# A change to a kernel

A Trainium2 kernel in raw Bass. Each change is traced through the code before it is run; then its result is given, and at the end why.

## The inputs

The reference program's inputs, by name, type and shape:

~~~text
dense_ctx: float32 [1024, 16]
ids: int32 [1024, 39]
tbl_0: float32 [125000, 16]
tbl_1: float32 [1000, 16]
tbl_2: float32 [1250, 16]
tbl_3: float32 [1000, 16]
tbl_4: float32 [1000, 16]
tbl_5: float32 [1000, 16]
tbl_6: float32 [125000, 16]
tbl_7: float32 [1000, 16]
tbl_8: float32 [125000, 16]
tbl_9: float32 [1250, 16]
tbl_10: float32 [12500, 16]
tbl_11: float32 [1000, 16]
tbl_12: float32 [12500, 16]
tbl_13: float32 [125000, 16]
tbl_14: float32 [125000, 16]
tbl_15: float32 [1250, 16]
tbl_16: float32 [1000, 16]
tbl_17: float32 [12500, 16]
tbl_18: float32 [1250, 16]
tbl_19: float32 [12500, 16]
tbl_20: float32 [12500, 16]
tbl_21: float32 [1000, 16]
tbl_22: float32 [1000, 16]
tbl_23: float32 [1250, 16]
tbl_24: float32 [1000, 16]
tbl_25: float32 [1000, 16]
tbl_26: float32 [1000, 16]
tbl_27: float32 [1000, 16]
tbl_28: float32 [1000, 16]
tbl_29: float32 [12500, 16]
tbl_30: float32 [125000, 16]
tbl_31: float32 [1000, 16]
tbl_32: float32 [125000, 16]
tbl_33: float32 [125000, 16]
tbl_34: float32 [1000, 16]
tbl_35: float32 [12500, 16]
tbl_36: float32 [1250, 16]
tbl_37: float32 [125000, 16]
tbl_38: float32 [125000, 16]
W_top1: float32 [272, 512]
b_top1: float32 [512]
W_top2: float32 [512, 256]
b_top2: float32 [256]
W_top3: float32 [256, 1]
L0_rec_w0: float32 [39, 39, 128]
L0_rec_w1: float32 [39, 64, 128]
L0_rec_w2: float32 [39, 64, 128]
L0_rec_b0: float32 [128]
L0_rec_b1: float32 [128]
L0_rec_b2: float32 [128]
~~~

## The kernel

This version passes the check below.

~~~python
from contextlib import ExitStack
import concourse.bass as bass
from concourse import mybir
P = 128
F32 = mybir.dt.float32
F32R = mybir.dt.float32r
I32 = mybir.dt.int32
ALU = mybir.AluOpType
ACT = mybir.ActivationFunctionType
AX = mybir.AxisListType
BATCH, FIELDS, DIM = 1024, 39, 16
SIZE = 128
HALF = SIZE // 2
DENSE, TOP1, TOP2 = 16, 512, 256
BT = P
NBT = BATCH // BT
DT = 4
COLS = DT * BT
TPB = DIM // DT
TILES = NBT * TPB
DELTAS = FIELDS // 2 + 1
REP0 = 3
ROWS0 = REP0 * FIELDS
CH0 = -(-DELTAS // REP0)
R, C = 8, 16
NI = -(-FIELDS // R)
NJ = HALF // C
CHK = NI * NJ
PAIR = 2
GROUPS = (-(-CH0 // PAIR), CHK // PAIR, CHK // PAIR)
PLACE0 = (0, GROUPS[0], GROUPS[0] + GROUPS[1])
PER_STEP = sum(GROUPS)
SPLIT = (1, 3, 5, 7)
NSPLIT = len(SPLIT)
LO_LAG = 2
RING = 4
PARTS = 2
T_SLOTS = 4
A_SLOTS = 4
assert PER_STEP % RING == 0 and NSPLIT % PARTS == 0 and CHK % PAIR == 0 and NJ % PAIR == 0
WHOLE_CHUNKS = [c for c in range(CHK) if c // PAIR not in SPLIT]
SPLIT_CHUNKS = [c for c in range(CHK) if c // PAIR in SPLIT]
def chunks_of(layer, g):
    return range(PAIR * g, min(PAIR * g + PAIR, CH0 if layer == 0 else CHK))
def is_split(layer, g):
    return layer > 0 and g in SPLIT
def slot_of(layer, g):
    return (PLACE0[layer] + g) % RING
def layers_of(step):
    return [(layer, step - layer) for layer in range(3) if 0 <= step - layer < TILES]
def number_groups():
    t = {k: {} for k in ("number", "split", "whole_held", "split_held", "part_held")}
    slots, parts, n = {}, [], 0
    for step in range(TILES + 2):
        for layer, _ in layers_of(step):
            for g in range(GROUPS[layer]):
                at, slot = (step, layer, g), slot_of(layer, g)
                t["number"][at], t["split"][at] = n, len(parts)
                if slot in slots:
                    kind, number = slots[slot]
                    t[kind][at] = number
                slots[slot] = ("whole_held", n)
                if is_split(layer, g):
                    if len(parts) >= PARTS:
                        t["part_held"][at] = parts[-PARTS]
                    slots[slot] = ("split_held", len(parts))
                    parts.append(n)
                n += 1
    return t
TABLE = number_groups()
GROWTH = {k: TPB * (2 * NSPLIT if k in ("split", "split_held") else PER_STEP) for k in TABLE}
for _k in TABLE:
    for _s, _l, _g in TABLE["number"]:
        if 2 * TPB <= _s < TPB * (NBT - 1):
            _now, _then = TABLE[_k].get((_s, _l, _g)), TABLE[_k].get((_s - TPB, _l, _g))
            assert _now == (None if _then is None else _then + GROWTH[_k])
def known(i):
    return type(i) is int
def tile_exists(i, j, lag):
    return not known(i) or 0 <= TPB * i + j - lag < TILES
def look_up(table, i, j, layer, g=0):
    if known(i):
        return TABLE[table].get((TPB * i + j, layer, g))
    first = TABLE[table].get((TPB + j, layer, g))
    return None if first is None else (i - 1) * GROWTH[table] + first
def turn(i, j, lag, slots):
    return i * (TPB // slots) + (j - lag) // slots
def build(nc, tables, ids, ident, w0a, w0b, w1, w2, w1s, w2s, biases, dense_t, wt1, wt1d, wt2, wt3, out):
    ctx = ExitStack()
    with ctx:
        def sb(name, shape, dt=F32):
            return ctx.enter_context(nc.sbuf_tensor(name, shape, dt))
        def pb(name, shape):
            return ctx.enter_context(nc.psum_tensor(name, shape, F32))
        def sem(name):
            return ctx.enter_context(nc.semaphore(name))
        id_sb = sb("id_sb", [P, P])
        w0_sb = sb("w0_sb", [ROWS0, CH0, SIZE])
        w1_sb = sb("w1_sb", [P, len(WHOLE_CHUNKS), SIZE])
        w2_sb = sb("w2_sb", [P, len(WHOLE_CHUNKS), SIZE])
        w_hi = sb("w_hi", [P, 2, len(SPLIT_CHUNKS), SIZE], F32R)
        w_lo = sb("w_lo", [P, 2, len(SPLIT_CHUNKS), SIZE], F32R)
        bias_sb = sb("bias_sb", [P, 9])
        dense_sb = sb("dense_sb", [DENSE, BATCH])
        wt1_sb = sb("wt1_sb", [P, 2, TOP1])
        wt1d_sb = sb("wt1d_sb", [DENSE, TOP1])
        wt2_sb = sb("wt2_sb", [P, TOP1 // P, TOP2])
        wt3_sb = sb("wt3_sb", [P, TOP2 // P])
        idx = sb("idx", [P, FIELDS], I32)
        gathered = sb("gathered", [P, FIELDS, DIM])
        emb = sb("emb", [P, DIM, ROWS0])
        x0 = sb("x0", [ROWS0, T_SLOTS, COLS])
        x0_rot = sb("x0_rot", [ROWS0, CH0, COLS])
        x0_spread = sb("x0_spread", [P, A_SLOTS, NI, COLS])
        x1 = sb("x1", [HALF, COLS])
        x2 = sb("x2", [P, COLS])
        x1_spread = sb("x1_spread", [P, NJ, COLS])
        x2_spread = sb("x2_spread", [P, 2, NJ, COLS])
        prod = sb("prod", [P, RING, PAIR, COLS])
        hi = sb("hi", [P, PARTS, PAIR, COLS], F32R)
        lo = sb("lo", [P, PARTS, PAIR, COLS], F32R)
        flat = prod[:].rearrange("p r c n -> p (r c n)")
        n_split = len(SPLIT_CHUNKS) * SIZE
        stage = flat[:, 0:2 * n_split].rearrange("p (l c n) -> p l c n", l=2, n=SIZE)
        w0b_sb = flat[0:ROWS0, 2 * n_split:2 * n_split + CH0 * SIZE].rearrange("p (c n) -> p c n", n=SIZE)
        direct = sb("direct", [P, 4, COLS])
        direct2 = sb("direct2", [P, 2, COLS])
        part = sb("part", [P, 2, BT, TPB])
        pooled = sb("pooled", [P, 2, BT])
        h1 = sb("h1", [P, TOP1 // P, BT])
        h2 = sb("h2", [P, TOP2 // P, BT])
        y = sb("y", [1, BATCH])
        z = [pb(f"z{layer}", [SIZE, COLS]) for layer in range(3)]
        turned = pb("turned", [P, 2, COLS])
        h1_ps = pb("h1_ps", [P, TOP1 // P, BT])
        h2_ps = pb("h2_ps", [P, TOP2 // P, BT])
        y_ps = pb("y_ps", [1, COLS])
        w0_landed = sem("w0_landed")
        w_landed = sem("w_landed")
        bias_landed = sem("bias_landed")
        id_landed = sem("id_landed")
        top_landed = sem("top_landed")
        stage_landed = sem("stage_landed")
        hi_weights = sem("hi_weights")
        w0_summed = sem("w0_summed")
        lo_weights = sem("lo_weights")
        idx_landed = sem("idx_landed")
        rows_free = sem("rows_free")
        ids_there = sem("ids_there")
        rows_gathered = sem("rows_gathered")
        emb_ready = sem("emb_ready")
        tile_turned = sem("tile_turned")
        x0_ready = sem("x0_ready")
        rot_landed = sem("rot_landed")
        spread_landed = [sem(f"spread_landed{s}") for s in range(A_SLOTS)]
        x1_spread_landed = sem("x1_spread_landed")
        x2_spread_landed = [sem(f"x2_spread_landed{s}") for s in range(2)]
        x0_saved = sem("x0_saved")
        x1_saved = sem("x1_saved")
        x2_saved = sem("x2_saved")
        group_made = sem("group_made")
        hi_made = sem("hi_made")
        lo_made = sem("lo_made")
        group_used = sem("group_used")
        z_done = [sem(f"z{layer}_done") for layer in range(3)]
        x1_ready = sem("x1_ready")
        x2_ready = sem("x2_ready")
        direct_ready = [sem(f"direct{layer}_ready") for layer in range(3)]
        direct_summed = sem("direct_summed")
        direct2_summed = sem("direct2_summed")
        pooled_ready = sem("pooled_ready")
        h1_done = sem("h1_done")
        h1_ready = sem("h1_ready")
        h2_done = sem("h2_done")
        h2_ready = sem("h2_ready")
        y_done = sem("y_done")
        y_ready = sem("y_ready")
        out_written = sem("out_written")
        x0_dram = nc.dram_tensor("x0_dram", (T_SLOTS, 2 * FIELDS, COLS), F32, kind="Internal")
        x1_dram = nc.dram_tensor("x1_dram", (2, HALF, COLS), F32, kind="Internal")
        x2_dram = nc.dram_tensor("x2_dram", (2, HALF, COLS), F32, kind="Internal")
        block = ctx.enter_context(nc.Block())
        @block.sync
        def _(sp):
            sp.dma_start(id_sb[:], ident).then_inc(id_landed, 16)
            sp.dma_start(bias_sb[:], biases).then_inc(bias_landed, 16)
            sp.dma_start(w0_sb[:], w0a).then_inc(w0_landed, 16)
            sp.dma_start(w0b_sb, w0b).then_inc(w0_landed, 16)
            sp.dma_start(stage[:, 0], w1s).then_inc(stage_landed, 16)
            sp.dma_start(stage[:, 1], w2s).then_inc(stage_landed, 16)
            sp.dma_start(w1_sb[:], w1).then_inc(w_landed, 16)
            sp.dma_start(w2_sb[:], w2).then_inc(w_landed, 16)
            for dst, src in ((dense_sb, dense_t), (wt1_sb, wt1), (wt1d_sb, wt1d), (wt2_sb, wt2), (wt3_sb, wt3)):
                sp.dma_start(dst[:], src).then_inc(top_landed, 16)
            def save_x0(i, j, lag):
                slot = (j - lag) % T_SLOTS
                sp.wait_ge(x0_ready, TPB * i + j - lag + 1)
                sp.dma_start(x0_dram[slot], x0[0:2 * FIELDS, slot, :]).then_inc(x0_saved, 16)
            def rotate_x0(i, j, lag):
                slot = (j - lag) % T_SLOTS
                sp.wait_ge(x0_saved, 16 * (TPB * i + j - lag + 1))
                for r in range(REP0):
                    src = bass.AP(x0_dram, (slot * 2 * FIELDS + r) * COLS,
                                  [[COLS, FIELDS], [REP0 * COLS, CH0], [1, COLS]])
                    sp.dma_start(x0_rot[r * FIELDS:(r + 1) * FIELDS, :, :], src).then_inc(rot_landed, 16)
            def spread_x0(i, j, lag):
                slot = (j - lag) % T_SLOTS
                src = bass.AP(x0_dram, slot * 2 * FIELDS * COLS, [[0, C], [NI * COLS, R], [1, NI * COLS]])
                sp.dma_start(x0_spread[:, slot, :, :].rearrange("p i n -> p (i n)"),
                             src).then_inc(spread_landed[slot], 16)
            def save_half(i, j, lag, x, ready, dram, saved):
                sp.wait_ge(ready, TPB * i + j - lag + 1)
                sp.dma_start(dram[(j - lag) % 2], x).then_inc(saved, 16)
            def spread_half(i, j, lag, dram, saved, spread, landed):
                sp.wait_ge(saved, 16 * (TPB * i + j - lag + 1))
                src = bass.AP(dram, (j - lag) % 2 * HALF * COLS, [[NJ * COLS, C], [0, R], [1, NJ * COLS]])
                sp.dma_start(spread.rearrange("p j n -> p (j n)"), src).then_inc(landed, 16)
            def step(i, j):
                if tile_exists(i, j, -1):
                    save_x0(i, j, -1)
                if tile_exists(i, j, 0):
                    save_half(i, j, 0, x1[:], x1_ready, x1_dram, x1_saved)
                if tile_exists(i, j, -1):
                    rotate_x0(i, j, -1)
                    spread_x0(i, j, -1)
                if tile_exists(i, j, 1):
                    save_half(i, j, 1, x2[HALF:P], x2_ready, x2_dram, x2_saved)
                if tile_exists(i, j, 0):
                    spread_half(i, j, 0, x1_dram, x1_saved, x1_spread, x1_spread_landed)
                if tile_exists(i, j, 1):
                    spread_half(i, j, 1, x2_dram, x2_saved, x2_spread[:, (j - 1) % 2],
                                x2_spread_landed[(j - 1) % 2])
            save_x0(0, 0, 0)
            rotate_x0(0, 0, 0)
            spread_x0(0, 0, 0)
            for j in range(TPB):
                step(0, j)
            with sp.Fori(1, NBT - 1) as i:
                for j in range(TPB):
                    step(i, j)
            for j in range(TPB + 1):
                step(NBT - 1, j)
            sp.wait_ge(y_ready, NBT)
            sp.dma_start(out.rearrange("b o -> o b"), y[:]).then_inc(out_written, 16)
            sp.wait_ge(out_written, 16)
        @block.gpsimd
        def _(pool):
            def gather(b):
                if not known(b) or b > 0:
                    pool.wait_ge(emb_ready, REP0 * b)
                    pool.sem_inc(rows_free, 1)
                pool.dma_start(idx[:], ids[b]).then_inc(idx_landed, 16)
                pool.wait_ge(idx_landed, 16 * (b + 1))
                pool.sem_inc(ids_there, 1)
                for f in range(FIELDS):
                    pool.indirect_dma_start(gathered[:, f, :], None, tables[f],
                                            bass.IndirectOffsetOnAxis(idx[:, f:f + 1], 0)
                                            ).then_inc(rows_gathered, 16)
            gather(0)
            with pool.Fori(1, NBT) as b:
                gather(b)
        @block.tensor
        def _(pe):
            def turn_tile(i, j, lag):
                q, bank = (j - lag) % TPB, (j - lag) % 2
                pe.wait_ge(emb_ready, REP0 * (turn(i, j, lag, TPB) + 1))
                if tile_exists(i, j, lag + 2):
                    pe.wait_ge(x0_ready, TPB * i + j - lag - 1)
                for d in range(DT):
                    mm = nc.tensor.transpose(turned[0:ROWS0, bank, d * BT:(d + 1) * BT],
                                             emb[:, q * DT + d, :], id_sb[:])
                mm.then_inc(tile_turned, 1)
            def interact(i, j, layer):
                t = TPB * i + j - layer
                if tile_exists(i, j, layer + 1):
                    pe.wait_ge(direct_ready[layer], t)
                    if layer < 2:
                        pe.wait_ge((x1_ready, x2_ready)[layer], t)
                w, rows = (w0_sb, w1_sb, w2_sb)[layer], ROWS0 if layer == 0 else P
                for g in range(GROUPS[layer]):
                    if is_split(layer, g):
                        part = SPLIT.index(g) % PARTS
                        for c in chunks_of(layer, g):
                            k, n = c % PAIR, SPLIT_CHUNKS.index(c)
                            if k == 0:
                                pe.wait_ge(hi_made, look_up("split", i, j, layer, g) + 1)
                            nc.tensor.matmul(z[layer][:], w_lo[:, layer - 1, n, :], hi[:, part, k, :],
                                             start=False, stop=False)
                            nc.tensor.matmul(z[layer][:], w_hi[:, layer - 1, n, :], hi[:, part, k, :],
                                             start=False, stop=False)
                            if k == 0:
                                pe.wait_ge(lo_made, look_up("split", i, j, layer, g) + 1)
                            mm = nc.tensor.matmul(z[layer][:], w_hi[:, layer - 1, n, :], lo[:, part, k, :],
                                                  start=False, stop=False)
                    else:
                        pe.wait_ge(group_made, look_up("number", i, j, layer, g) + 1)
                        for c in chunks_of(layer, g):
                            n = c if layer == 0 else WHOLE_CHUNKS.index(c)
                            mm = nc.tensor.matmul(z[layer][:], w[0:rows, n, :], prod[0:rows, slot_of(layer, g), c % PAIR, :],
                                                  start=(c == 0), stop=(g == GROUPS[layer] - 1 and c == chunks_of(layer, g)[-1]))
                    mm.then_inc(group_used, 1)
                pe.wait_ge(group_used, look_up("number", i, j, layer) + GROUPS[layer])
                pe.sem_inc(z_done[layer], 1)
            def top1(b):
                pe.wait_ge(pooled_ready, 2 * (b + 1))
                if not known(b) or b > 0:
                    pe.wait_ge(h1_ready, 4 * b)
                for m in range(TOP1 // P):
                    for k in range(2):
                        nc.tensor.matmul(h1_ps[:, m, :], wt1_sb[:, k, m * P:(m + 1) * P], pooled[:, k, :],
                                         start=(k == 0), stop=False)
                    mm = nc.tensor.matmul(h1_ps[:, m, :], wt1d_sb[:, m * P:(m + 1) * P],
                                          dense_sb[:, bass.ds(b * BT, BT)], start=False, stop=True)
                mm.then_inc(h1_done, 1)
            def top2(b):
                pe.wait_ge(h1_ready, 4 * (b + 1))
                if not known(b) or b > 0:
                    pe.wait_ge(h2_ready, 2 * b)
                for m in range(TOP2 // P):
                    for k in range(TOP1 // P):
                        mm = nc.tensor.matmul(h2_ps[:, m, :], wt2_sb[:, k, m * P:(m + 1) * P], h1[:, k, :],
                                              start=(k == 0), stop=(k == TOP1 // P - 1))
                mm.then_inc(h2_done, 1)
            def top3(b):
                pe.wait_ge(h2_ready, 2 * (b + 1))
                if not known(b) or b > 0:
                    pe.wait_ge(y_ready, b)
                for k in range(TOP2 // P):
                    mm = nc.tensor.matmul(y_ps[:, 0:BT], wt3_sb[:, k:k + 1], h2[:, k, :],
                                          start=(k == 0), stop=(k == TOP2 // P - 1))
                mm.then_inc(y_done, 1)
            def step(i, j):
                top = (not known(i) or i > 0)
                if tile_exists(i, j, 0):
                    interact(i, j, 0)
                if tile_exists(i, j, -2):
                    turn_tile(i, j, -2)
                if tile_exists(i, j, 1):
                    interact(i, j, 1)
                if top and j == 3:
                    top3(i - 1)
                if top and j == 2:
                    top1(i - 1)
                if tile_exists(i, j, 2):
                    interact(i, j, 2)
                if top and j == 2:
                    top2(i - 1)
            pe.wait_ge(id_landed, 16)
            turn_tile(0, 0, 0)
            turn_tile(0, 1, 0)
            pe.wait_ge(w0_summed, 1)
            pe.wait_ge(lo_weights, 1)
            pe.wait_ge(w_landed, 32)
            pe.wait_ge(top_landed, 80)
            for j in range(TPB):
                step(0, j)
            with pe.Fori(1, NBT - 1) as i:
                for j in range(TPB):
                    step(i, j)
            for j in range(TPB + 2):
                if j < TPB:
                    step(NBT - 1, j)
                elif j == TPB:
                    interact(NBT - 1, j, 1)
                    interact(NBT - 1, j, 2)
                else:
                    interact(NBT - 1, j, 2)
            top1(NBT - 1)
            top2(NBT - 1)
            top3(NBT - 1)
        @block.vector
        def _(dve):
            def lo_part(i, j, layer, g):
                part = SPLIT.index(g) % PARTS
                dve.wait_ge(hi_made, look_up("split", i, j, layer, g) + 1)
                nc.vector.tensor_tensor(lo[:, part], prod[:, slot_of(layer, g)], hi[:, part],
                                        ALU.subtract).then_inc(lo_made, 1)
            def products(i, j, layer):
                lag = layer
                if layer == 0:
                    dve.wait_ge(rot_landed, 16 * REP0 * (TPB * i + j + 1))
                else:
                    a = (j - lag) % A_SLOTS
                    dve.wait_ge(spread_landed[a], 16 * (turn(i, j, lag, A_SLOTS) + 1))
                    if layer == 1:
                        dve.wait_ge(x1_spread_landed, 16 * (TPB * i + j - lag + 1))
                        spread = x1_spread
                    else:
                        dve.wait_ge(x2_spread_landed[(j - lag) % 2], 16 * (turn(i, j, lag, 2) + 1))
                        spread = x2_spread[:, (j - lag) % 2]
                for g in range(GROUPS[layer]):
                    whole, split = look_up("whole_held", i, j, layer, g), look_up("split_held", i, j, layer, g)
                    if whole is not None:
                        dve.wait_ge(group_used, whole + 1)
                    if split is not None:
                        dve.wait_ge(lo_made, split + 1)
                    c0, n = chunks_of(layer, g)[0], len(chunks_of(layer, g))
                    if layer == 0:
                        rows = ROWS0
                        left, right = x0[:, j % T_SLOTS:j % T_SLOTS + 1, :], x0_rot[:, c0:c0 + n, :]
                    else:
                        rows = P
                        left, right = x0_spread[:, a, c0 // NJ:c0 // NJ + 1, :], spread[:, c0 % NJ:c0 % NJ + n, :]
                    nc.vector.tensor_tensor(prod[0:rows, slot_of(layer, g), 0:n, :],
                                            left.to_broadcast([rows, n, COLS]), right,
                                            ALU.mult).then_inc(group_made, 1)
                    if is_split(layer, g - LO_LAG):
                        lo_part(i, j, layer, g - LO_LAG)
                    if layer == 1 and g == 4:
                        sums(i, j)
                for g in range(GROUPS[layer] - LO_LAG, GROUPS[layer]):
                    if is_split(layer, g):
                        lo_part(i, j, layer, g)
            def sum_direct(i, j):
                t = TPB * i + j - 2
                dve.wait_ge(direct_ready[0], t + 1)
                dve.wait_ge(direct_ready[1], t + 1)
                nc.vector.tensor_reduce(part[:, 0, :, (j - 2) % TPB],
                                        direct[:, (j - 2) % 4, :].rearrange("p (d b) -> p b d", d=DT),
                                        AX.X, ALU.add).then_inc(direct_summed, 1)
            def sum_direct2(i, j):
                t = TPB * i + j - 3
                dve.wait_ge(direct_ready[2], t + 1)
                nc.vector.tensor_reduce(part[:, 1, :, (j - 3) % TPB],
                                        direct2[:, (j - 3) % 2, :].rearrange("p (d b) -> p b d", d=DT),
                                        AX.X, ALU.add).then_inc(direct2_summed, 1)
            def pool_batch_tile(b, layer01):
                if layer01:
                    dve.wait_ge(direct_summed, TPB * (b + 1))
                else:
                    dve.wait_ge(direct2_summed, TPB * (b + 1))
                if not known(b) or b > 0:
                    dve.wait_ge(h1_done, b)
                k = 0 if layer01 else 1
                nc.vector.tensor_reduce(pooled[:, k, :], part[:, k, :, :],
                                        AX.X, ALU.add).then_inc(pooled_ready, 1)
            def sums(i, j):
                top = not known(i) or i > 0
                if tile_exists(i, j, 2):
                    sum_direct(i, j)
                    if j == 1 and top:
                        pool_batch_tile(i - 1, True)
                if tile_exists(i, j, 3):
                    sum_direct2(i, j)
                    if j == 2 and top:
                        pool_batch_tile(i - 1, False)
            def step(i, j):
                for layer in range(3):
                    if tile_exists(i, j, layer):
                        products(i, j, layer)
            dve.wait_ge(w0_landed, 32)
            nc.vector.tensor_tensor(w0_sb[:], w0_sb[:], w0b_sb, ALU.add).then_inc(w0_summed, 1)
            dve.wait_ge(hi_weights, 1)
            nc.vector.tensor_tensor(w_lo[:], stage, w_hi[:], ALU.subtract).then_inc(lo_weights, 1)
            dve.wait_ge(lo_weights, 1)
            for j in range(TPB):
                step(0, j)
            with dve.Fori(1, NBT - 1) as i:
                for j in range(TPB):
                    step(i, j)
            for j in range(TPB):
                step(NBT - 1, j)
            last = NBT - 1
            step(last, TPB)
            sum_direct(last, TPB + 1)
            step(last, TPB + 1)
            pool_batch_tile(last, True)
            sum_direct2(last, TPB + 1)
            sum_direct2(last, TPB + 2)
            pool_batch_tile(last, False)
        @block.scalar
        def _(act):
            def hi_part(i, j, layer, g):
                held = look_up("part_held", i, j, layer, g)
                act.wait_ge(group_made, look_up("number", i, j, layer, g) + 1)
                if held is not None:
                    act.wait_ge(group_used, held + 1)
                nc.scalar.copy(hi[:, SPLIT.index(g) % PARTS], prod[:, slot_of(layer, g)]).then_inc(hi_made, 1)
            def leave(i, j, layer):
                t, jt = TPB * i + j - layer, j - layer
                act.wait_ge(z_done[layer], t + 1)
                zl, b = z[layer], bias_sb[:, layer:layer + 1]
                if layer == 2:
                    nc.scalar.activation(direct2[:, jt % 2, :], zl[:], ACT.Relu,
                                         bias=b).then_inc(direct_ready[2], 1)
                    return
                on = slice(0, HALF) if layer == 0 else slice(HALF, P)
                stay = slice(HALF, P) if layer == 0 else slice(0, HALF)
                x, ready, saved = ((x1, x1_ready, x1_saved), (x2, x2_ready, x2_saved))[layer]
                if tile_exists(i, j, layer + 1):
                    act.wait_ge(saved, 16 * t)
                nc.scalar.activation(x[on, :], zl[on, :], ACT.Relu,
                                     bias=b[on, :]).then_inc(ready, 1)
                nc.scalar.activation(direct[stay, jt % 4, :], zl[stay, :], ACT.Relu,
                                     bias=b[stay, :]).then_inc(direct_ready[layer], 1)
            def order_rows(b):
                act.wait_ge(rows_gathered, 16 * FIELDS * (b + 1))
                if not known(b) or b > 0:
                    act.wait_ge(tile_turned, TPB * b)
                for r in range(REP0):
                    nc.scalar.copy(emb[:, :, r * FIELDS:(r + 1) * FIELDS],
                                   gathered[:].rearrange("p f d -> p d f")).then_inc(emb_ready, 1)
            def take_x0(i, j, lag):
                t = TPB * i + j - lag
                act.wait_ge(tile_turned, t + 1)
                nc.scalar.copy(x0[:, (j - lag) % T_SLOTS, :],
                               turned[0:ROWS0, (j - lag) % 2, :]).then_inc(x0_ready, 1)
            def relu_top(b, src, dst, chunks, done, ready, col, read, reads):
                act.wait_ge(done, b + 1)
                if not known(b) or b > 0:
                    act.wait_ge(read, reads * b)
                for m in range(chunks):
                    nc.scalar.activation(dst[:, m, :], src[:, m, :], ACT.Relu,
                                         bias=bias_sb[:, col + m:col + m + 1]).then_inc(ready, 1)
            def relu_top1(b):
                relu_top(b, h1_ps, h1, TOP1 // P, h1_done, h1_ready, 3, h2_done, 1)
            def relu_top2(b):
                relu_top(b, h2_ps, h2, TOP2 // P, h2_done, h2_ready, 3 + TOP1 // P, y_done, 1)
            def take_y(b):
                act.wait_ge(y_done, b + 1)
                nc.scalar.copy(y[:, bass.ds(b * BT, BT)], y_ps[:, 0:BT]).then_inc(y_ready, 1)
            def step(i, j):
                top = not known(i) or i > 0
                for layer in range(3):
                    for g in range(GROUPS[layer]):
                        if is_split(layer, g) and tile_exists(i, j, layer):
                            hi_part(i, j, layer, g)
                        place = PLACE0[layer] + g
                        if place == RING - 1:
                            if tile_exists(i, j, 3):
                                leave(i, j - 1, 2)
                            if top and j == 3:
                                relu_top2(i - 1)
                        if place == PLACE0[1] + RING - 1:
                            if tile_exists(i, j, 0):
                                leave(i, j, 0)
                            if tile_exists(i, j, -2):
                                take_x0(i, j, -2)
                            if j == 1 and (not known(i) or i < NBT - 1):
                                order_rows(i + 1)
                        if place == PLACE0[2] + RING - 1:
                            if tile_exists(i, j, 1):
                                leave(i, j, 1)
                            if top and j == 2:
                                relu_top1(i - 1)
                            if top and j == 3:
                                take_y(i - 1)
            act.wait_ge(stage_landed, 32)
            nc.scalar.copy(w_hi[:], stage).then_inc(hi_weights, 1)
            act.wait_ge(bias_landed, 16)
            order_rows(0)
            take_x0(0, 0, 0)
            take_x0(0, 1, 0)
            for j in range(TPB):
                step(0, j)
            with act.Fori(1, NBT - 1) as i:
                for j in range(TPB):
                    step(i, j)
            last = NBT - 1
            for j in range(TPB):
                step(last, j)
            step(last, TPB)
            step(last, TPB + 1)
            leave(last, TPB + 1, 2)
            relu_top1(last)
            relu_top2(last)
            take_y(last)
def kernel(**inputs):
    import numpy as np
    import concourse.bacc as bacc
    from concourse.bass_utils import run_bass_kernel_spmd
    given = {k: np.asarray(v) for k, v in inputs.items()}
    w0 = given["L0_rec_w0"]
    w0a = np.zeros((ROWS0, CH0, SIZE), w0.dtype)
    w0b = np.zeros((ROWS0, CH0, SIZE), w0.dtype)
    h = np.arange(FIELDS)
    for delta in range(DELTAS):
        rows, c = slice(delta % REP0 * FIELDS, (delta % REP0 + 1) * FIELDS), delta // REP0
        w0a[rows, c] = w0[h, (h + delta) % FIELDS]
        if delta:
            w0b[rows, c] = w0[(h + delta) % FIELDS, h]
    def spread_weights(w):
        padded = np.zeros((R * NI, HALF, SIZE), w.dtype)
        padded[:FIELDS] = w
        return padded.reshape(R, NI, C, NJ, SIZE).transpose(2, 0, 1, 3, 4).reshape(P, CHK, SIZE)
    def swap(w, axis):
        return np.concatenate([w.take(range(HALF, SIZE), axis), w.take(range(HALF), axis)], axis)
    def columns(v):
        return v.reshape(-1, P).T
    t1 = given["W_top1"]
    w1 = spread_weights(swap(given["L0_rec_w1"], 2))
    w2 = spread_weights(given["L0_rec_w2"])
    arrays = {
        "ids": given["ids"].reshape(NBT, BT, FIELDS),
        "ident": np.eye(P, dtype=np.float32),
        "w0a": w0a,
        "w0b": w0b,
        "w1": w1[:, WHOLE_CHUNKS],
        "w2": w2[:, WHOLE_CHUNKS],
        "w1s": w1[:, SPLIT_CHUNKS],
        "w2s": w2[:, SPLIT_CHUNKS],
        "biases": np.concatenate([columns(v) for v in (given["L0_rec_b0"], swap(given["L0_rec_b1"], 0),
                                                       given["L0_rec_b2"], given["b_top1"], given["b_top2"])], 1),
        "dense_t": given["dense_ctx"].T,
        "wt1": np.stack([np.concatenate([t1[HALF:2 * HALF], t1[:HALF]]), t1[P:2 * P]], 1),
        "wt1d": t1[2 * P:],
        "wt2": given["W_top2"].reshape(TOP1 // P, P, TOP2).transpose(1, 0, 2),
        "wt3": given["W_top3"].reshape(TOP2 // P, P).T,
    }
    for f in range(FIELDS):
        arrays[f"tbl_{f}"] = given[f"tbl_{f}"]
    arrays = {k: np.ascontiguousarray(v) for k, v in arrays.items()}
    nc = bacc.Bacc("TRN2", target_bir_lowering=False, num_devices=1)
    aps = {k: nc.dram_tensor(k, v.shape, mybir.dt.from_np(v.dtype), kind="ExternalInput").ap()
           for k, v in arrays.items()}
    out = nc.dram_tensor("out", (BATCH, 1), F32, kind="ExternalOutput").ap()
    tables = [aps.pop(f"tbl_{f}") for f in range(FIELDS)]
    build(nc, tables, out=out, **aps)
    r = run_bass_kernel_spmd(nc, [arrays], core_ids=[0])
    return r.results[0]["out"]
~~~

## The check

Each version is built for the chip and then run in the instruction-level simulator with its race detector on. The run must end, and the outputs must be finite and agree with the reference within bounds. A version can fail by a data race, a semaphore race, a deadlock, NaN or inf, wrong values, a read of memory that it has not written, or a refusal by the build. The simulator fills memory that was never written with NaN and refuses most reads of bytes that still belong to an earlier tile.

## Change 1, to the kernel above

~~~diff
--- before.py
+++ after.py
@@ -33,10 +33,11 @@
 SPLIT = (1, 3, 5, 7)
 NSPLIT = len(SPLIT)
 LO_LAG = 2
-RING = 4
-PARTS = 2
-T_SLOTS = 4
-A_SLOTS = 4
+RING = 8
+PARTS = 4
+LEAVE = 7
+X0_SLOTS = 2
+X0_SAVED = 4
 assert PER_STEP % RING == 0 and NSPLIT % PARTS == 0 and CHK % PAIR == 0 and NJ % PAIR == 0
 WHOLE_CHUNKS = [c for c in range(CHK) if c // PAIR not in SPLIT]
 SPLIT_CHUNKS = [c for c in range(CHK) if c // PAIR in SPLIT]
@@ -109,13 +110,12 @@
         idx = sb("idx", [P, FIELDS], I32)
         gathered = sb("gathered", [P, FIELDS, DIM])
         emb = sb("emb", [P, DIM, ROWS0])
-        x0 = sb("x0", [ROWS0, T_SLOTS, COLS])
+        x0 = sb("x0", [ROWS0, X0_SLOTS, COLS])
         x0_rot = sb("x0_rot", [ROWS0, CH0, COLS])
-        x0_spread = sb("x0_spread", [P, A_SLOTS, NI, COLS])
+        x0_spread = [sb(f"x0_spread{layer}", [P, NI, COLS]) for layer in (1, 2)]
         x1 = sb("x1", [HALF, COLS])
         x2 = sb("x2", [P, COLS])
-        x1_spread = sb("x1_spread", [P, NJ, COLS])
-        x2_spread = sb("x2_spread", [P, 2, NJ, COLS])
+        x_spread = [sb(f"x{layer}_spread", [P, NJ, COLS]) for layer in (1, 2)]
         prod = sb("prod", [P, RING, PAIR, COLS])
         hi = sb("hi", [P, PARTS, PAIR, COLS], F32R)
         lo = sb("lo", [P, PARTS, PAIR, COLS], F32R)
@@ -152,9 +152,7 @@
         tile_turned = sem("tile_turned")
         x0_ready = sem("x0_ready")
         rot_landed = sem("rot_landed")
-        spread_landed = [sem(f"spread_landed{s}") for s in range(A_SLOTS)]
-        x1_spread_landed = sem("x1_spread_landed")
-        x2_spread_landed = [sem(f"x2_spread_landed{s}") for s in range(2)]
+        spreads_landed = [sem(f"spreads{layer}_landed") for layer in (1, 2)]
         x0_saved = sem("x0_saved")
         x1_saved = sem("x1_saved")
         x2_saved = sem("x2_saved")
@@ -176,7 +174,7 @@
         y_done = sem("y_done")
         y_ready = sem("y_ready")
         out_written = sem("out_written")
-        x0_dram = nc.dram_tensor("x0_dram", (T_SLOTS, 2 * FIELDS, COLS), F32, kind="Internal")
+        x0_dram = nc.dram_tensor("x0_dram", (X0_SAVED, 2 * FIELDS, COLS), F32, kind="Internal")
         x1_dram = nc.dram_tensor("x1_dram", (2, HALF, COLS), F32, kind="Internal")
         x2_dram = nc.dram_tensor("x2_dram", (2, HALF, COLS), F32, kind="Internal")
         block = ctx.enter_context(nc.Block())
@@ -193,46 +191,45 @@
             for dst, src in ((dense_sb, dense_t), (wt1_sb, wt1), (wt1d_sb, wt1d), (wt2_sb, wt2), (wt3_sb, wt3)):
                 sp.dma_start(dst[:], src).then_inc(top_landed, 16)
             def save_x0(i, j, lag):
-                slot = (j - lag) % T_SLOTS
                 sp.wait_ge(x0_ready, TPB * i + j - lag + 1)
-                sp.dma_start(x0_dram[slot], x0[0:2 * FIELDS, slot, :]).then_inc(x0_saved, 16)
+                sp.dma_start(x0_dram[(j - lag) % X0_SAVED],
+                             x0[0:2 * FIELDS, (j - lag) % X0_SLOTS, :]).then_inc(x0_saved, 16)
             def rotate_x0(i, j, lag):
-                slot = (j - lag) % T_SLOTS
                 sp.wait_ge(x0_saved, 16 * (TPB * i + j - lag + 1))
                 for r in range(REP0):
-                    src = bass.AP(x0_dram, (slot * 2 * FIELDS + r) * COLS,
+                    src = bass.AP(x0_dram, ((j - lag) % X0_SAVED * 2 * FIELDS + r) * COLS,
                                   [[COLS, FIELDS], [REP0 * COLS, CH0], [1, COLS]])
                     sp.dma_start(x0_rot[r * FIELDS:(r + 1) * FIELDS, :, :], src).then_inc(rot_landed, 16)
-            def spread_x0(i, j, lag):
-                slot = (j - lag) % T_SLOTS
-                src = bass.AP(x0_dram, slot * 2 * FIELDS * COLS, [[0, C], [NI * COLS, R], [1, NI * COLS]])
-                sp.dma_start(x0_spread[:, slot, :, :].rearrange("p i n -> p (i n)"),
-                             src).then_inc(spread_landed[slot], 16)
             def save_half(i, j, lag, x, ready, dram, saved):
                 sp.wait_ge(ready, TPB * i + j - lag + 1)
                 sp.dma_start(dram[(j - lag) % 2], x).then_inc(saved, 16)
-            def spread_half(i, j, lag, dram, saved, spread, landed):
+            def spread(i, j, lag, layer):
+                dram, saved = ((x1_dram, x1_saved), (x2_dram, x2_saved))[layer - 1]
+                landed = spreads_landed[layer - 1]
+                src = bass.AP(x0_dram, (j - lag) % X0_SAVED * 2 * FIELDS * COLS,
+                              [[0, C], [NI * COLS, R], [1, NI * COLS]])
+                sp.dma_start(x0_spread[layer - 1][:].rearrange("p i n -> p (i n)"), src).then_inc(landed, 16)
                 sp.wait_ge(saved, 16 * (TPB * i + j - lag + 1))
                 src = bass.AP(dram, (j - lag) % 2 * HALF * COLS, [[NJ * COLS, C], [0, R], [1, NJ * COLS]])
-                sp.dma_start(spread.rearrange("p j n -> p (j n)"), src).then_inc(landed, 16)
+                sp.dma_start(x_spread[layer - 1][:].rearrange("p j n -> p (j n)"), src).then_inc(landed, 16)
             def step(i, j):
+                if tile_exists(i, j, 2):
+                    if tile_exists(i, j, 3):
+                        sp.wait_ge(group_made, look_up("number", i, j, 0 if tile_exists(i, j, 0) else
+                                                       1 if tile_exists(i, j, 1) else 2))
+                    spread(i, j, 2, 2)
                 if tile_exists(i, j, -1):
                     save_x0(i, j, -1)
                 if tile_exists(i, j, 0):
                     save_half(i, j, 0, x1[:], x1_ready, x1_dram, x1_saved)
                 if tile_exists(i, j, -1):
                     rotate_x0(i, j, -1)
-                    spread_x0(i, j, -1)
                 if tile_exists(i, j, 1):
                     save_half(i, j, 1, x2[HALF:P], x2_ready, x2_dram, x2_saved)
                 if tile_exists(i, j, 0):
-                    spread_half(i, j, 0, x1_dram, x1_saved, x1_spread, x1_spread_landed)
-                if tile_exists(i, j, 1):
-                    spread_half(i, j, 1, x2_dram, x2_saved, x2_spread[:, (j - 1) % 2],
-                                x2_spread_landed[(j - 1) % 2])
+                    spread(i, j, 0, 1)
             save_x0(0, 0, 0)
             rotate_x0(0, 0, 0)
-            spread_x0(0, 0, 0)
             for j in range(TPB):
                 step(0, j)
             with sp.Fori(1, NBT - 1) as i:
@@ -335,6 +332,8 @@
                     interact(i, j, 0)
                 if tile_exists(i, j, -2):
                     turn_tile(i, j, -2)
+                if top and j == 3:
+                    top2(i - 1)
                 if tile_exists(i, j, 1):
                     interact(i, j, 1)
                 if top and j == 3:
@@ -343,8 +342,6 @@
                     top1(i - 1)
                 if tile_exists(i, j, 2):
                     interact(i, j, 2)
-                if top and j == 2:
-                    top2(i - 1)
             pe.wait_ge(id_landed, 16)
             turn_tile(0, 0, 0)
             turn_tile(0, 1, 0)
@@ -380,14 +377,7 @@
                 if layer == 0:
                     dve.wait_ge(rot_landed, 16 * REP0 * (TPB * i + j + 1))
                 else:
-                    a = (j - lag) % A_SLOTS
-                    dve.wait_ge(spread_landed[a], 16 * (turn(i, j, lag, A_SLOTS) + 1))
-                    if layer == 1:
-                        dve.wait_ge(x1_spread_landed, 16 * (TPB * i + j - lag + 1))
-                        spread = x1_spread
-                    else:
-                        dve.wait_ge(x2_spread_landed[(j - lag) % 2], 16 * (turn(i, j, lag, 2) + 1))
-                        spread = x2_spread[:, (j - lag) % 2]
+                    dve.wait_ge(spreads_landed[layer - 1], 32 * (TPB * i + j - lag + 1))
                 for g in range(GROUPS[layer]):
                     whole, split = look_up("whole_held", i, j, layer, g), look_up("split_held", i, j, layer, g)
                     if whole is not None:
@@ -397,16 +387,17 @@
                     c0, n = chunks_of(layer, g)[0], len(chunks_of(layer, g))
                     if layer == 0:
                         rows = ROWS0
-                        left, right = x0[:, j % T_SLOTS:j % T_SLOTS + 1, :], x0_rot[:, c0:c0 + n, :]
+                        left, right = x0[:, j % X0_SLOTS:j % X0_SLOTS + 1, :], x0_rot[:, c0:c0 + n, :]
                     else:
                         rows = P
-                        left, right = x0_spread[:, a, c0 // NJ:c0 // NJ + 1, :], spread[:, c0 % NJ:c0 % NJ + n, :]
+                        left = x0_spread[layer - 1][:, c0 // NJ:c0 // NJ + 1, :]
+                        right = x_spread[layer - 1][:, c0 % NJ:c0 % NJ + n, :]
                     nc.vector.tensor_tensor(prod[0:rows, slot_of(layer, g), 0:n, :],
                                             left.to_broadcast([rows, n, COLS]), right,
                                             ALU.mult).then_inc(group_made, 1)
                     if is_split(layer, g - LO_LAG):
                         lo_part(i, j, layer, g - LO_LAG)
-                    if layer == 1 and g == 4:
+                    if layer == 2 and g == 1:
                         sums(i, j)
                 for g in range(GROUPS[layer] - LO_LAG, GROUPS[layer]):
                     if is_split(layer, g):
@@ -462,10 +453,8 @@
                 step(NBT - 1, j)
             last = NBT - 1
             step(last, TPB)
-            sum_direct(last, TPB + 1)
             step(last, TPB + 1)
             pool_batch_tile(last, True)
-            sum_direct2(last, TPB + 1)
             sum_direct2(last, TPB + 2)
             pool_batch_tile(last, False)
         @block.scalar
@@ -503,7 +492,7 @@
             def take_x0(i, j, lag):
                 t = TPB * i + j - lag
                 act.wait_ge(tile_turned, t + 1)
-                nc.scalar.copy(x0[:, (j - lag) % T_SLOTS, :],
+                nc.scalar.copy(x0[:, (j - lag) % X0_SLOTS, :],
                                turned[0:ROWS0, (j - lag) % 2, :]).then_inc(x0_ready, 1)
             def relu_top(b, src, dst, chunks, done, ready, col, read, reads):
                 act.wait_ge(done, b + 1)
@@ -526,19 +515,19 @@
                         if is_split(layer, g) and tile_exists(i, j, layer):
                             hi_part(i, j, layer, g)
                         place = PLACE0[layer] + g
-                        if place == RING - 1:
+                        if place == LEAVE:
                             if tile_exists(i, j, 3):
                                 leave(i, j - 1, 2)
-                            if top and j == 3:
-                                relu_top2(i - 1)
-                        if place == PLACE0[1] + RING - 1:
+                        if place == PLACE0[1] + LEAVE:
                             if tile_exists(i, j, 0):
                                 leave(i, j, 0)
                             if tile_exists(i, j, -2):
                                 take_x0(i, j, -2)
                             if j == 1 and (not known(i) or i < NBT - 1):
                                 order_rows(i + 1)
-                        if place == PLACE0[2] + RING - 1:
+                            if top and j == 3:
+                                relu_top2(i - 1)
+                        if place == PLACE0[2] + LEAVE:
                             if tile_exists(i, j, 1):
                                 leave(i, j, 1)
                             if top and j == 2:
~~~

### Trace

1. The diff in order.
 - Constants: RING 4→8, PARTS 2→4; new LEAVE=7, X0_SLOTS=2, X0_SAVED=4.
 - SBUF: `x0` has 2 slots; `x0_spread` and `x_spread` become one buffer each for layers 1 and 2; `prod`, `hi`, `lo` double.
 - Semaphores: `spreads_landed[0..1]` replace the per-slot ones.
 - SP: layer 2's x0 and x2 spreads move to the top of a step with lag 2, behind a `group_made` wait; layer 1's two spreads share one function at lag 0; `spread_x0` is removed.
 - PE: `top2` moves from the end of j=2 to j=3 before layer 1.
 - DVE: one `spreads_landed` wait; new left/right operands; `sums` moves to layer 2, g=1; two tail sums are removed.
 - ACT: `x0` slot modulo 2; leaves at places 7, 11, 21; `relu_top2` at place 11.

2. Shapes and tables. CH0=7, NI=5, NJ=4, CHK=20, GROUPS=(4,10,10), PLACE0=(0,4,14), PER_STEP=24, TILES=32. 24%8=0 and 4%4=0, so the first assert holds. In steady state the previous holder of a slot is 8 groups back and the previous user of a part is 4 splits back, with growth 96 and 32 per four steps. The periodicity assert holds.

3. Space, bytes per partition. Weights, identity, bias, dense and top weights (through `wt3_sb`): 47148. `idx`, `gathered`, `emb`: 10140, giving 57288. `x0` 4096, `x0_rot` 14336, x0 spreads 20480, `x1`+`x2` 4096, x spreads 16384: 116680. `prod` 32768, `hi` and `lo` 32768: 182216. `direct` and `direct2` 12288, `part` 4096, `pooled` 1024, `h1` 2048, `h2` 1024, `y` 4096: 206792. The Trainium skill's SBUF page gives about 208 KiB usable, so about 6,000 bytes remain. PSUM is unchanged.

4. `stage` and `w0b_sb` alias `prod`. They take elements 0–2943 of 8192, that is slots 0–2. The first product follows `dve.wait_ge(lo_weights, 1)`, and the ACT read of stage precedes `hi_weights`. No new overlap.

5. Is a split group's slot or part reused early? Slot reuse waits `lo_made`, which follows `hi_made`; PE reads only `hi` and `lo` there. `hi_part` waits `group_used` for the user 4 splits back, which is the same `SPLIT.index(g)`. The matching `lo` write waits that `hi_made`. Ordered.

6. `x0` with 2 slots: `take_x0(i, j, -2)` at step t writes the slot of tile t. ACT has first run `leave(i, j, 0)`, whose `z_done[0]` wait implies the layer 0 products of tile t. Those waited `rot_landed`, issued after the `x0_saved` wait, so the save's read is over too. Step 0 has no `hi_part`, and the same leave covers it.

7. `x0_rot` for tile t+1 is rewritten after `save_half(i, j, 0, ...)` waited `x1_ready` t+1, after the products of tile t. Closed by that kept line.

8. Layer 1 spreads at step t overwrite what tile t-1's products read in step t. SP has waited `x2_ready` ≥ t in `save_half(i, j, 1, ...)`, which comes from `leave(i, j, 1)` after z1. Both DMAs follow it. The reader waits 32*(t+1) and the next pair is issued only after that reader, so a partial count cannot satisfy it.

9. Layer 2 spreads at step t overwrite buffers read in step t-1. The wait is `group_made` ≥ the number of the step's first group, so every earlier product is complete. It also shows that tile t-3's spread has landed, which frees slot (t+1)%4 = (t-3)%4 of `x0_dram` for the later save, and the x2 slot of tile t-3 for tile t-1. Middle trip, step 10: spread tile 8, save tile 11 over tile 7, whose spread ran in step 9.

10. Moved sums. At place 15 of step s, `direct_ready[2]` for tile s-3 comes from ACT place 7 of step s, which needs `z_done[2]` from step s-1 and `hi_part` of layer 1 g1 and g3. `direct_ready[1]` for s-2 came in step s-1. At j=2, PE's `top1` needs the second pooled result from place 15, which needs group place 7 used, already past on PE. `direct2` slot t%2 is rewritten at step t+3 after the read in t+1. No cycle.

11. Moved `top2`: `relu_top1` runs at j=2 place 21, `top2` at j=3 before layer 1, `relu_top2` at place 11, `top3` after layer 1. ACT's place 11 needs `hi_part` g7 and `z_done[0]`, neither of which depends on `top3`. Closed.

12. First trips on SP: step 0 has no layer 2 spread. Step 2 has `tile_exists(0, 2, 2)` true and lag 3 false, so tile 0 is spread without the group wait. It waits `x2_saved` ≥ 16, saved in step 1. Fine. DVE step 2 waits 32. Met.

13. Last trips: does SP reach every lag 2 spread? Tile t is spread in step t+2, so tile 31 needs step 33, that is step(7, 5). The SP tail, between hunks and unchanged (both neighbouring hunks carry offset -3), is `for j in range(TPB + 1): step(NBT - 1, j)`, so j=0..4, steps 28..32. The last call spreads tile 28+4-2=30. Previously the x2 spread had lag 1 and tile 31 fell in step 32, so the bound sufficed.

14. Count. Tiles 0..30 give 31 spreads of 32, so `spreads_landed[1]` ends at 992. DVE's `step(last, TPB + 1)` has `tile_exists(7, 5, 2)` true (31 < 32) and runs `dve.wait_ge(spreads_landed[layer - 1], 32 * (TPB * i + j - lag + 1))` = 32*32 = 1024. No other line increments that semaphore. SP meanwhile sits in `sp.wait_ge(y_ready, NBT)`, which needs the last pooled result from DVE. PE waits for layer 2's `group_made` and ACT for its `hi_part`. All stay stopped.

15. Could the layer 1 tail also be short? Tile 31 is spread in step 31, inside the loop. The removed tail `sum_direct(last, TPB + 1)` is replaced by sums in steps 32 and 33 (tiles 30, 31), and `sum_direct2` gets 29, 30, then 31 explicitly. Those are complete apart from the block.

16. Weighing. The slot, ring and DRAM reuses close through `group_used`, `lo_made`, `group_made`, `x2_ready` and `z_done[0]`. The missing step 33 on SP is certain on every schedule: a wait for 1024 against a maximum of 992. The forecast is a hang near the end of the run, with no earlier race found.

Verdict before the run: it deadlocks (chance of passing: 3 in 100).

### Result

The version deadlocked.

~~~text
DeadlockException: Deadlock detected!
simulate(): machine quiescent with 40 timeline(s) still parked — deadlock:
  core 0 I-2355: parked on SemWait { wait: SyncWait { sync_type: semaphore, id: 122, ant_name: Some("group_made"), wait_mode: sem_ge_imm, wait_value: Some(759), wait_reg: None }, receive_overhead_ns: 29 }
  core 0 I-312: parked on SemWait { wait: SyncWait { sync_type: semaphore, id: 142, ant_name: Some("y_ready"), wait_mode: sem_ge_imm, wait_value: Some(8), wait_reg: None }, receive_overhead_ns: 0 }
  core 0 I-3517: parked on SemWait { wait: SyncWait { sync_type: semaphore, id: 118, ant_name: Some("spreads2_landed"), wait_mode: sem_ge_imm, 
~~~

## Trying a fix

Steps 13 and 14 found it. In the message, `group_made` >= 759 fits PE's wait for group 758, the first of step 33; `y_ready` >= 8 is SP's. The `spreads2_landed` entry is cut before its value. SP has to run `step(NBT - 1, TPB + 1)` too.

~~~diff
--- before.py
+++ after.py
@@ -236,5 +236,5 @@
                 for j in range(TPB):
                     step(i, j)
-            for j in range(TPB + 1):
+            for j in range(TPB + 2):
                 step(NBT - 1, j)
             sp.wait_ge(y_ready, NBT)
~~~

The added SP step has only lag 2 in range. It waits for `group_made` >= 758, which is 4 + 14 + 30*24 + 20, all groups before step 33, and then issues the two spreads of tile 31. `spreads2_landed` reaches 1024 and the layer 2 products can run. The buffers are free at that wait and no allocation grows. The end of the run, now exercised for the first time, is the remaining risk; its sums and pooled counts close on paper. Chance of passing: 92 in 100.

The patched version passed the check.

The run confirms that SP's extra step ends the hang and that no further fault shows in the simulator; the patched version was not run on a chip. The patch cures the fault and gives up nothing of the change. In the forecast, "only lag 2 in range" is false: `tile_exists(7, 5, 3)` also holds, and it selects the `group_made` wait. Lag 2 is the only one with transfers there.

## Why change 1 failed

The deciding rule is semaphore arithmetic in the code: a wait above the total of all increments never ends. A chip would hang as well (not run), since the increments are missing from the program itself.

In the kernel before the change, the x2 spread had lag 1, so tile 31 fell in step 32, SP's last, and the bound was enough.

The trace in hindsight. The forecast was right, by the real cause; steps 13 and 14 decided it. False details:
- Step 10, "needs group place 7 used": place 7 is layer 1's g=3, a split group, so DVE's wait for that slot is on `lo_made`.
- Step 13, "both neighbouring hunks carry offset -3": the earlier one starts at −2 (`-193,46 +191,45`) and ends at −3.

SP's tail rested on lines outside the diff but printed in the kernel. The patched version differs from the failing one only in that bound, which settles the slot, space and moved-sum doubts for this check only.

To carry over. When a change increases the lag of a producer inside a software-pipelined step, recount the tail loop's last step on that engine against the last tile, and compare the semaphore's total with the consumer's final wait.
